# Gated sparse feed-forward block followed by a phasor linear-recurrence stack

A Trainium2 kernel in Tile, and a series of changes to it. Each change is traced through the code, then its result is given.

The kernel first splits the gate, up, down and input weights into FP16 high and low parts and builds the phase tables, then walks eight chunks of 128 time steps for two batches. For each row tile `stage0` normalises x, multiplies by the gate, up and ternary weights, zeroes the 688 smallest gate magnitudes of 1376 and writes the down-projected residual to `x1d` and its normalised halves to `xnd`. `chunk` runs four recurrent layers with both batches stacked on the 128 partitions, using VectorE scans, small matmuls and ScalarE activations, and `finish` combines the result with a final gate. If any row's fast selection missed its window, `flags` sends the whole computation through the bitwise slow path under `tc.If`. All on-chip tiles come from tagged pools, whose slot rotation and generated semaphores order the engines and the DMAs.

## The inputs

The reference program's inputs, by name, type and shape:

~~~text
L0_attn_x: float32 [2, 1024, 512]
L0_attn_w_gate: float32 [1376, 512]
L0_attn_w_up: float32 [1376, 512]
L0_attn_w_down: float32 [512, 1376]
L0_ffn_weight: float32 [512, 512]
L0_ffn_bias: float32 [512]
L1_attn_Win: float32 [64, 512]
L1_attn_bin: float32 [64]
L1_attn_ln1_w: float32 [4, 64]
L1_attn_ln1_b: float32 [4, 64]
L1_attn_phz_re: float32 [4, 64]
L1_attn_phz_im: float32 [4, 64]
L1_attn_lc_re: float32 [4, 64]
L1_attn_lc_im: float32 [4, 64]
L1_attn_sc_lin: float32 [4, 64]
L1_attn_ln2_w: float32 [4, 64]
L1_attn_ln2_b: float32 [4, 64]
L1_attn_W1: float32 [4, 256, 64]
L1_attn_b1: float32 [4, 256]
L1_attn_W2: float32 [4, 64, 256]
L1_attn_b2: float32 [4, 64]
L1_attn_lnl_w: float32 [64]
L1_attn_lnl_b: float32 [64]
L1_attn_Wout: float32 [512, 64]
L1_attn_bout: float32 [512]
L1_ffn_W: float32 [512, 512]
L1_ffn_bias: float32 [512]
L1_ffn_A: float32 [16, 16, 512]
L1_ffn_Bf: float32 [16, 512, 16]
L1_ffn_coeffs: float32 [16]
L1_ffn_scales: float32 [16]
~~~

## The kernel

This version passes the check below.

~~~python
from contextlib import ExitStack
import numpy as np
import concourse.bass as bass
import concourse.tile as tile
from concourse import bass_isa, mybir
from concourse._compat import with_exitstack
from concourse.masks import make_identity
F32 = mybir.dt.float32
F16 = mybir.dt.float16
BF16 = mybir.dt.bfloat16
I32 = mybir.dt.int32
U32 = mybir.dt.uint32
AF = mybir.ActivationFunctionType
ALU = mybir.AluOpType
AX = mybir.AxisListType
P = 128
B = 2
S = 1024
H = 512
I = 1376
NTOK = B * S
NT = NTOK // P
NC = S // P
KC = H // P
IC = 11
IPAD = IC * P
ILAST = I - (IC - 1) * P
KZERO = I // 2
D = 64
DFF = 256
NL = 4
NBLK = [(0, 512), (512, 512), (1024, 352)]
EPS = 1e-5
XS = 1024.0
WTOP = 2.0 ** 14
BIG = 1e38
ALPHA = 0.79
KAPPA = 760.0
OMEGA = 64.0
WIN = 8
CTGT = KZERO - WIN // 2
DEAD = 2.0
NCOUNT = 4
V_BIN = 0
V_LN1W, V_LN1B, V_LN2W, V_LN2B = 1, 5, 9, 13
V_SCL, V_B2 = 17, 21
V_LNLW, V_LNLB = 25, 26
V_PR, V_PI, V_LR, V_LI = 27, 31, 35, 39
V_B1 = 43
NV = 51
@with_exitstack
def recurrent_block_kernel(
    ctx: ExitStack,
    tc: tile.TileContext,
    x: bass.AP,
    wg: bass.AP,
    wu: bass.AP,
    wd: bass.AP,
    wt: bass.AP,
    win: bass.AP,
    w1: bass.AP,
    w2: bass.AP,
    wout: bass.AP,
    vecs: bass.AP,
    rows: bass.AP,
    lw: bass.AP,
    la: bass.AP,
    lb: bass.AP,
    lcs: bass.AP,
    out: bass.AP,
):
    nc = tc.nc
    V, A, G, T = nc.vector, nc.scalar, nc.gpsimd, nc.tensor
    x1d = tc.dram_tile([NTOK, H], F32, name="x1d")
    xnd = [tc.dram_tile([NTOK, H], F16, name=f"xnd{i}") for i in range(2)]
    const = ctx.enter_context(tc.tile_pool(name="const", bufs=1))
    wpool = ctx.enter_context(tc.tile_pool(name="wts", bufs=1))
    bigp = ctx.enter_context(tc.tile_pool(name="big", bufs=6))
    hp = ctx.enter_context(tc.tile_pool(name="half", bufs=2))
    xp = ctx.enter_context(tc.tile_pool(name="xp", bufs=2))
    sp = ctx.enter_context(tc.tile_pool(name="small", bufs=4))
    cp = ctx.enter_context(tc.tile_pool(name="chunk", bufs=2))
    pm = ctx.enter_context(tc.tile_pool(name="pmm", bufs=4, space=bass.MemoryType.PSUM))
    pc = ctx.enter_context(tc.tile_pool(name="pch", bufs=2, space=bass.MemoryType.PSUM))
    def bigt():
        return bigp.tile([P, I], F32, name="big", tag="big")
    def mmt():
        return pm.tile([P, 512], F32, name="mm", tag="mm")
    def cht():
        return pc.tile([P, 512], F32, name="ch", tag="ch")
    ident = const.tile([P, P], F32, name="ident")
    make_identity(nc, ident)
    cmat = const.tile([P, P], F32, name="cmat")
    V.tensor_copy(cmat, ident)
    for b in range(B):
        s_ = slice(b * D, (b + 1) * D)
        V.tensor_scalar(cmat[s_, s_], cmat[s_, s_], -1.0 / D, None, ALU.add)
    nhalf = const.tile([P, 4], F32, name="nhalf")
    G.memset(nhalf, -0.5)
    iota8 = const.tile([P, 8], F32, name="iota8")
    G.iota(iota8, [[1, 8]], base=0, channel_multiplier=0, allow_small_or_imprecise_dtypes=True)
    sgn2 = const.tile([P, 2], F32, name="sgn2")
    G.memset(sgn2[:, 0:1], 1.0)
    G.memset(sgn2[:, 1:2], -1.0)
    cva = const.tile([P, 6], F32, name="cva")
    cvb = const.tile([P, 6], F32, name="cvb")
    for c, (a_, b_) in enumerate(
        [
            (ALPHA / I, 0.0),
            (0.0, 0.0),
            ((ALPHA - OMEGA) / I, 0.0),
            (0.0, -2 * KAPPA * OMEGA),
            ((ALPHA + OMEGA) / I, 0.0),
            (0.0, 2 * KAPPA * OMEGA),
        ]
    ):
        G.memset(cva[:, c : c + 1], a_)
        G.memset(cvb[:, c : c + 1], b_)
    flags = const.tile([P, NT], F32, name="flags")
    vec = const.tile([P, NV], F32, name="vec")
    bias0 = const.tile([P, H], F32, name="bias0")
    bias1 = const.tile([P, H], F32, name="bias1")
    bout = const.tile([P, H], F32, name="bout")
    def vc(i, n=1):
        return vec[:, i : i + n]
    def load_x(row):
        t = xp.tile([P, H], F32, name="x", tag="f2", bufs=9)
        nc.sync.dma_start(out=t, in_=x[bass.ds(row, P), :])
        return t
    def tile_row(i):
        return (i % B) * S + (i // B) * P
    xtiles = {0: load_x(tile_row(0))}
    wt_raw = []
    for g in range(2):
        t = bigt()[:, 0 : 2 * H].rearrange("p (c d) -> p c d", d=H)
        nc.sync.dma_start(out=t, in_=wt[g * 2 * P : (g + 1) * 2 * P, :].rearrange("(c p) d -> p c d", p=P))
        wt_raw.append(t)
    def load_raw(dram):
        ts = []
        for k in range(KC):
            t = bigt()
            nc.sync.dma_start(out=t, in_=dram[k * P : (k + 1) * P, :])
            ts.append(t)
        return ts
    def absmax_of(name, parts):
        m = sp.tile([P, 8], F32, name="am" + name, bufs=1)
        G.memset(m, 1e-30)
        for c, ap in enumerate(parts):
            n = ap.shape[0]
            V.tensor_reduce(m[0:n, c : c + 1], ap, AX.X, ALU.max, apply_absolute_value=True)
        r = sp.tile([P, 1], F32, name="ar" + name, bufs=1)
        V.tensor_reduce(r, m, AX.X, ALU.max)
        V.tensor_scalar(r, r, 1e30, None, ALU.min)
        g = sp.tile([P, 1], F32, name="ag" + name, bufs=1)
        G.partition_all_reduce(g, r, P, bass_isa.ReduceOp.max)
        e = const.tile([P, 1], F32, name="ex" + name)
        V.tensor_scalar(e.bitcast(I32), g.bitcast(I32), 0x7F800000, None, ALU.bitwise_and)
        si = sp.tile([P, 1], F32, name="si" + name, bufs=1)
        V.tensor_scalar(si.bitcast(I32), e.bitcast(I32), -1.0, 2130706432.0, ALU.mult, ALU.add)
        sc = const.tile([P, 1], F32, name="sc" + name)
        V.tensor_scalar(sc, si, WTOP, None, ALU.mult)
        return e, si, sc
    def split_weight(dst, raw, sc, n=P):
        hi, lo = dst
        A.activation(hi, raw, AF.Copy, scale=sc[0:n])
        V.scalar_tensor_tensor(lo, raw, sc[0:n], hi, ALU.mult, ALU.subtract)
    raw_g = load_raw(wg)
    nc.sync.dma_start(out=vec, in_=vecs)
    nc.sync.dma_start(out=bias0, in_=rows[0:1, :].to_broadcast([P, H]))
    xtiles[1] = load_x(tile_row(1))
    qT = wpool.tile([P, KC, H], F16, name="qT")
    q = bigp.tile([P, 4, H], F16, name="q", tag="big")
    ident16 = const.tile([P, P], F16, name="ident16")
    V.tensor_copy(ident16, ident)
    thr = sp.tile([P, 2, 4], F32, name="thr", bufs=1)
    rs_ = sp.tile([P, 4], F32, name="rs_", bufs=1)
    for c in range(4):
        V.tensor_reduce(
            rs_[:, c : c + 1], wt_raw[c // 2][:, c % 2, :], AX.X, ALU.add, apply_absolute_value=True
        )
    V.tensor_scalar(thr[:, 0, :], rs_, 1.0 / H, 0.7, ALU.mult, ALU.mult)
    V.tensor_scalar(thr[:, 1, :], thr[:, 0, :], -1.0, None, ALU.mult)
    for c in range(4):
        wc = wt_raw[c // 2][:, c % 2, :]
        ng = hp.tile([P, H], BF16, name="ng", tag="msk", bufs=1)
        V.tensor_scalar(ng, wc, thr[:, 1, c : c + 1], None, ALU.is_lt)
        V.scalar_tensor_tensor(q[:, c, :], wc, thr[:, 0, c : c + 1], ng, ALU.is_gt, ALU.subtract)
    for k in range(KC):
        ps = pc.tile([P, 512], F16, name="chq", tag="ch")
        for c in range(4):
            T.transpose(ps[:, c * P : (c + 1) * P], q[:, c, k * P : (k + 1) * P], ident16)
        A.copy(qT[:, k, :], ps)
    wgh = wpool.tile([P, 2, KC, I], F16, name="wgh")
    wuh = wpool.tile([P, 2, KC, I], F16, name="wuh")
    wdh = wpool.tile([P, 2, IC, H], F16, name="wdh")
    eg, sgi, sg = absmax_of("g", raw_g)
    for k in range(KC):
        split_weight((wgh[:, 0, k, :], wgh[:, 1, k, :]), raw_g[k], sg)
    raw_u = load_raw(wu)
    eu, sui, su_ = absmax_of("u", raw_u)
    for k in range(KC):
        split_weight((wuh[:, 0, k, :], wuh[:, 1, k, :]), raw_u[k], su_)
    ginv = const.tile([P, 1], F32, name="ginv")
    V.tensor_scalar(ginv, eg, 1.0 / (XS * WTOP), None, ALU.mult)
    uinv = const.tile([P, 1], F32, name="uinv")
    V.tensor_scalar(uinv, sgi, 2.0 ** -29, None, ALU.mult)
    dgrp = [(2 * g, 2) for g in range(5)] + [(10, 1)]
    raw_d = []
    for c0, n in dgrp:
        t = bigt()[:, 0 : n * H].rearrange("p (c i) -> p c i", i=H)
        if c0 == IC - 1:
            t = t[0:ILAST]
        np_ = t.shape[0]
        nc.sync.dma_start(out=t, in_=wd[c0 * P : c0 * P + n * np_, :].rearrange("(c p) i -> p c i", p=np_))
        raw_d.append(t)
    ed, sdi, sd = absmax_of("d", [t.rearrange("p c i -> p (c i)") for t in raw_d])
    for (c0, n), t in zip(dgrp, raw_d):
        np_ = t.shape[0]
        split_weight((wdh[0:np_, 0, c0 : c0 + n, :], wdh[0:np_, 1, c0 : c0 + n, :]), t, sd, np_)
    dinv = const.tile([P, 1], F32, name="dinv")
    V.tensor_scalar(dinv, eg, 2.0 ** -9, None, ALU.mult)
    V.tensor_tensor(dinv, dinv, eu, ALU.mult)
    V.tensor_tensor(dinv, dinv, ed, ALU.mult)
    nc.sync.dma_start(out=bias1, in_=rows[1:2, :].to_broadcast([P, H]))
    nc.sync.dma_start(out=bout, in_=rows[2:3, :].to_broadcast([P, H]))
    w1t = wpool.tile([P, NL, DFF], F32, name="w1t")
    nc.sync.dma_start(out=w1t, in_=w1)
    w2t = wpool.tile([P, NL, 2, D], F32, name="w2t")
    nc.sync.dma_start(out=w2t, in_=w2)
    wot = wpool.tile([P, H], F32, name="wot")
    nc.sync.dma_start(out=wot, in_=wout)
    winh = wpool.tile([P, 2, KC, D], F16, name="winh")
    winr = xp.tile([P, KC, D], F32, name="winr", bufs=1)
    nc.sync.dma_start(out=winr, in_=win.rearrange("(c p) d -> p c d", p=P))
    ei, sii, si_ = absmax_of("i", [winr.rearrange("p c d -> p (c d)")])
    split_weight((winh[:, 0], winh[:, 1]), winr, si_)
    iinv = const.tile([P, 1], F32, name="iinv")
    V.tensor_scalar(iinv, ei, 1.0 / (XS * WTOP), None, ALU.mult)
    rad = const.tile([P, NL], F32, name="rad")
    tab = const.tile([P, NL, 2, P], F32, name="tab")
    st0 = const.tile([P, NL, 2], F32, name="st0")
    with tc.tile_pool(name="phz", bufs=1) as zp:
        m2 = zp.tile([P, NL], F32, name="m2")
        t2 = zp.tile([P, NL], F32, name="t2")
        hf = zp.tile([P, NL], F32, name="hf")
        zr = zp.tile([P, NL], F32, name="zr")
        ph = zp.tile([P, 2, NL], F32, name="ph")
        mx = zp.tile([P, 2, NL], F32, name="mx")
        V.tensor_scalar(mx[:, 0], vc(V_PR, NL), -1.0, None, ALU.mult)
        V.tensor_tensor(mx[:, 0], mx[:, 0], vc(V_PR, NL), ALU.max)
        V.tensor_scalar(mx[:, 1], vc(V_PI, NL), -1.0, None, ALU.mult)
        V.tensor_tensor(mx[:, 1], mx[:, 1], vc(V_PI, NL), ALU.max)
        V.tensor_tensor(mx[:, 0], mx[:, 0], mx[:, 1], ALU.max)
        V.tensor_scalar(zr, mx[:, 0], 1e-30, None, ALU.is_lt)
        V.tensor_scalar(mx[:, 0], mx[:, 0], 1e-30, None, ALU.max)
        V.reciprocal(mx[:, 1], mx[:, 0])
        V.tensor_tensor(ph[:, 0], vc(V_PR, NL), mx[:, 1], ALU.mult)
        V.tensor_tensor(ph[:, 1], vc(V_PI, NL), mx[:, 1], ALU.mult)
        V.tensor_tensor(ph[:, 0], ph[:, 0], zr, ALU.add)
        V.tensor_tensor(m2, ph[:, 0], ph[:, 0], ALU.mult)
        V.tensor_tensor(t2, ph[:, 1], ph[:, 1], ALU.mult)
        V.tensor_tensor(m2, m2, t2, ALU.add)
        G.tensor_tensor(hf, m2, nhalf, ALU.pow)
        V.tensor_tensor(tab[:, :, 0, 0], ph[:, 0], hf, ALU.mult)
        V.tensor_tensor(tab[:, :, 1, 0], ph[:, 1], hf, ALU.mult)
        V.tensor_tensor(m2, m2, hf, ALU.mult)
        V.tensor_tensor(m2, m2, mx[:, 0], ALU.mult)
        A.activation(rad, m2, AF.Tanh)
        ta = zp.tile([P, NL, P // 2], F32, name="ta")
        n = 1
        while n < P:
            cm = tab[:, :, 0, n - 1 : n].to_broadcast([P, NL, n])
            sm = tab[:, :, 1, n - 1 : n].to_broadcast([P, NL, n])
            c0, s0_ = tab[:, :, 0, 0:n], tab[:, :, 1, 0:n]
            c1, s1_ = tab[:, :, 0, n : 2 * n], tab[:, :, 1, n : 2 * n]
            G.tensor_tensor(ta[:, :, 0:n], s0_, sm, ALU.mult)
            G.tensor_tensor(c1, c0, cm, ALU.mult)
            G.tensor_tensor(c1, c1, ta[:, :, 0:n], ALU.subtract)
            G.tensor_tensor(ta[:, :, 0:n], c0, sm, ALU.mult)
            G.tensor_tensor(s1_, s0_, cm, ALU.mult)
            G.tensor_tensor(s1_, s1_, ta[:, :, 0:n], ALU.add)
            n *= 2
        V.tensor_tensor(st0[:, :, 0], vc(V_LR, NL), vc(V_SCL, NL), ALU.mult)
        V.tensor_tensor(st0[:, :, 1], vc(V_LI, NL), vc(V_SCL, NL), ALU.mult)
        V.tensor_scalar(st0[:, :, 1], st0[:, :, 1], -1.0, None, ALU.mult)
    def layernorm_split(xt, hi, lo):
        bst = sp.tile([P, 6], F32, name="bst")
        V.bn_stats(bst, xt)
        mv = sp.tile([P, 2], F32, name="mv")
        V.bn_aggr(mv, bst)
        rs = sp.tile([P, 1], F32, name="rs")
        G.tensor_scalar(rs, mv[:, 1:2], XS ** -2, EPS * XS ** -2, ALU.mult, ALU.add)
        G.tensor_tensor(rs, rs, nhalf[:, 0:1], ALU.pow)
        xn = xp.tile([P, H], F32, name="xn", tag="f2", bufs=9)
        V.tensor_scalar(xn, xt, mv[:, 0:1], rs, ALU.subtract, ALU.mult)
        A.copy(hi, xn)
        V.tensor_tensor(lo, xn, hi, ALU.subtract)
    def select_fast(v, idx):
        sm = sp.tile([P, 1], F32, name="ssum")
        return sm
    def stage0(row, flag_col, xt, slow=False):
        xh = xp.tile([P, 2, H], F16, name="xh", tag="xh")
        layernorm_split(xt, xh[:, 0], xh[:, 1])
        xT = xp.tile([P, 2, KC, P], F16, name="xT", tag="xT")
        for j in range(2):
            nc.sync.dma_start_transpose(out=xT[:, j], in_=xh[:, j])
        ps = mmt()
        for j in range(2):
            for k in range(KC):
                T.matmul(ps, lhsT=xT[:, j, k], rhs=qT[:, k, :], start=(j + k == 0), stop=(j == 1 and k == KC - 1))
        gl = xp.tile([P, H], F32, name="gl", tag="f2", bufs=9)
        V.scalar_tensor_tensor(gl, ps, 1.0 / XS, bias0, ALU.mult, ALU.add)
        A.activation(gl, gl, AF.Silu)
        def proj(wh, o, n):
            ps = mmt()
            i = 0
            for k in range(KC):
                for jx, jw in ((0, 0), (0, 1), (1, 0)):
                    T.matmul(
                        ps[:, 0:n],
                        lhsT=xT[:, jx, k],
                        rhs=wh[:, jw, k, o : o + n],
                        start=(i == 0),
                        stop=(i == 3 * KC - 1),
                    )
                    i += 1
            return ps[:, 0:n]
        s = bigt()[:, 0:I]
        v = bigt()[:, 0:I]
        u = bigt()[:, 0:I]
        for o, n in NBLK:
            A.activation(s[:, o : o + n], proj(wgh, o, n), AF.Silu, scale=ginv)
        smv = sp.tile([P, 1], F32, name="smv")
        A.activation(v, s, AF.Abs, accum_out=smv)
        for o, n in NBLK:
            V.scalar_tensor_tensor(u[:, o : o + n], proj(wuh, o, n), uinv, s[:, o : o + n], ALU.mult, ALU.mult)
        w = v
        msk = hp.tile([P, I], BF16, name="msk", tag="msk", bufs=1)
        cnt = sp.tile([P, 1], F32, name="cnt")
        jj = sp.tile([P, 1], F32, name="jj")
        if not slow:
            st = sp.tile([P, 6], F32, name="st")
            V.scalar_tensor_tensor(st, cva, smv, cvb, ALU.mult, ALU.add)
            for r in range(NCOUNT):
                junk = hp.tile([P, I], BF16, name="junk", tag="junk", bufs=1)
                sc = sp.tile([P, 1], F32, name="sc")
                A.activation(junk, v, AF.Sign, bias=st[:, 0:1], scale=-1.0, accum_out=sc)
                cl = sp.tile([P, 1], F32, name="cl")
                off = float(I - 2 * CTGT)
                V.tensor_scalar(cl, sc, -off - DEAD, -off + DEAD, ALU.max, ALU.min)
                V.tensor_tensor(st[:, 1:2], sc, cl, ALU.subtract)
                mk = sp.tile([P, 2], F32, name="mk")
                V.tensor_scalar(mk, sgn2, st[:, 1:2], 0.0, ALU.mult, ALU.is_lt)
                V.copy_predicated(
                    st[:, 2:6].rearrange("p (a b) -> p a b", b=2),
                    mk.bitcast(U32).rearrange("p (a b) -> p a b", b=1).to_broadcast([P, 2, 2]),
                    st[:, 0:2].rearrange("p (a b) -> p a b", a=1).to_broadcast([P, 2, 2]),
                )
                df = sp.tile([P, 2], F32, name="df")
                V.tensor_tensor(df, st[:, 4:6], st[:, 2:4], ALU.subtract)
                rc = sp.tile([P, 1], F32, name="rc")
                V.reciprocal(rc, df[:, 1:2])
                tt = sp.tile([P, 1], F32, name="tt")
                V.scalar_tensor_tensor(tt, df[:, 0:1], rc, st[:, 3:4], ALU.mult, ALU.mult)
                V.tensor_tensor(st[:, 0:1], st[:, 2:3], tt, ALU.subtract)
            V.tensor_scalar(msk, v, st[:, 0:1], None, ALU.is_lt, ALU.add, accum_out=cnt)
            V.tensor_scalar(jj, cnt, -1.0, float(KZERO), ALU.mult, ALU.add)
            pad = sp.tile([P, 8], F32, name="pad")
            V.tensor_scalar(pad, iota8, jj, -BIG, ALU.is_ge, ALU.mult)
            fl = sp.tile([P, 1], F32, name="fl")
            V.tensor_scalar(fl, jj, WIN / 2.0, None, ALU.subtract)
            V.tensor_tensor(flags[:, flag_col : flag_col + 1], fl, fl, ALU.mult)
            V.scalar_tensor_tensor(w, msk, -BIG, v, ALU.mult, ALU.subtract)
            m8 = sp.tile([P, 8], F32, name="m8")
            V.max(m8, w)
            V.tensor_tensor(m8, m8, pad, ALU.min)
            V.match_replace(w, m8, w, -BIG)
            V.scalar_tensor_tensor(u, w, -BIG / 2, u, ALU.is_gt, ALU.mult)
        else:
            thr_ = sp.tile([P, 1], I32, name="thr_")
            V.memset(thr_, 0)
            for bit in range(30, -1, -1):
                cand = sp.tile([P, 1], I32, name="cand")
                V.tensor_scalar(cand, thr_, 1 << bit, None, ALU.bitwise_or)
                V.tensor_scalar(msk, v, cand.bitcast(F32), None, ALU.is_lt, ALU.add, accum_out=cnt)
                ok = sp.tile([P, 1], F32, name="ok")
                V.tensor_scalar(ok, cnt, float(KZERO - 1), None, ALU.is_le)
                V.copy_predicated(thr_, ok.bitcast(U32), cand)
            tf = thr_.bitcast(F32)
            V.tensor_scalar(msk, v, tf, None, ALU.is_lt, ALU.add, accum_out=cnt)
            V.tensor_scalar(jj, cnt, -1.0, float(KZERO), ALU.mult, ALU.add)
            w = bigt()
            V.tensor_scalar(w, v, tf, None, ALU.is_equal)
            V.tensor_tensor_scan(v, w, w, 0.0, ALU.bypass, ALU.add)
            V.scalar_tensor_tensor(w, v, jj, w, ALU.is_le, ALU.mult)
            V.tensor_tensor(w, w, msk, ALU.add)
            V.scalar_tensor_tensor(u, w, 0.5, u, ALU.is_lt, ALU.mult)
        ph = hp.tile([P, 2, IPAD], F16, name="ph", tag="ph", bufs=1)
        G.memset(ph[:, :, I:IPAD], 0.0)
        A.copy(ph[:, 0, 0:I], u)
        V.tensor_tensor(ph[:, 1, 0:I], u, ph[:, 0, 0:I], ALU.subtract)
        pT = hp.tile([P, 2, IC, P], F16, name="pT", tag="pT", bufs=2)
        for j in range(2):
            nc.sync.dma_start_transpose(out=pT[:, j], in_=ph[:, j])
        ps = mmt()
        i = 0
        for c in range(IC):
            n = P if c < IC - 1 else ILAST
            for jx, jw in ((0, 0), (0, 1), (1, 0)):
                T.matmul(
                    ps,
                    lhsT=pT[0:n, jx, c],
                    rhs=wdh[0:n, jw, c, :],
                    start=(i == 0),
                    stop=(i == 3 * IC - 1),
                )
                i += 1
        x1 = xp.tile([P, H], F32, name="x1", tag="f2", bufs=9)
        V.scalar_tensor_tensor(x1, ps, dinv, gl, ALU.mult, ALU.mult)
        G.tensor_tensor(x1, x1, xt, ALU.add)
        nc.sync.dma_start(out=x1d[bass.ds(row, P), :], in_=x1)
        xh2 = xp.tile([P, 2, H], F16, name="xh", tag="xh")
        layernorm_split(x1, xh2[:, 0], xh2[:, 1])
        for j in range(2):
            nc.sync.dma_start(out=xnd[j][bass.ds(row, P), :], in_=xh2[:, j])
    hl = const.tile([P, NC, P], F32, name="hl")
    stt = const.tile([P, NL, 2], F32, name="stt")
    def load_xT(row):
        xT = cp.tile([P, 2, KC, P], F16, name="x2T", tag="x2T", bufs=2)
        for j in range(2):
            nc.sync.dma_start_transpose(out=xT[:, j], in_=xnd[j][bass.ds(row, P), :])
        return xT
    def ln_ch(h):
        cps = cht()
        T.matmul(cps[:, 0:P], lhsT=h, rhs=cmat, start=True, stop=True)
        ss = sp.tile([P, 2], F32, name="ss")
        jk = cp.tile([P, P], F32, name="jk")
        for b in range(B):
            A.activation(
                jk[:, b * D : (b + 1) * D],
                cps[:, b * D : (b + 1) * D],
                AF.Square,
                accum_out=ss[:, b : b + 1],
            )
        rs = sp.tile([P, 2], F32, name="rs2")
        G.tensor_scalar(rs, ss, 1.0 / D, EPS, ALU.mult, ALU.add)
        G.tensor_tensor(rs, rs, nhalf[:, 0:2], ALU.pow)
        xh = cp.tile([P, P], F32, name="xhat")
        V.tensor_tensor(
            xh.rearrange("p (b d) -> p b d", b=B),
            cps[:, 0:P].rearrange("p (b d) -> p b d", b=B),
            rs.rearrange("p (b o) -> p b o", o=1).to_broadcast([P, B, D]),
            ALU.mult,
        )
        tps = cht()
        T.transpose(tps[:, 0:P], xh, ident)
        return tps[:, 0:P]
    def chunk(c):
        xTs = [load_xT(b * S + c * P) for b in range(B)]
        ps = cht()
        i = 0
        for k in range(KC):
            for jx, jw in ((0, 0), (0, 1), (1, 0)):
                for b in range(B):
                    T.matmul(
                        ps[b * D : (b + 1) * D, 0:P],
                        lhsT=winh[:, jw, k, :],
                        rhs=xTs[b][:, jx, k],
                        start=(i == 0),
                        stop=(i == 3 * KC - 1),
                    )
                i += 1
        h = cp.tile([P, P], F32, name="h", tag="h", bufs=4)
        V.tensor_scalar(h, ps[:, 0:P], iinv, vc(V_BIN), ALU.mult, ALU.add)
        for l in range(NL):
            tps = ln_ch(h)
            y = cp.tile([P, P], F32, name="y")
            A.activation(y, tps, AF.Silu, bias=vc(V_LN1B + l), scale=vc(V_LN1W + l))
            ab = cp.tile([P, 2, P], F32, name="ab")
            V.scalar_tensor_tensor(
                ab,
                y.rearrange("p (o t) -> p o t", o=1).to_broadcast([P, 2, P]),
                vc(V_SCL + l),
                tab[:, l],
                ALU.mult,
                ALU.mult,
            )
            sc = cp.tile([P, 2, P], F32, name="sc2")
            src = st0 if c == 0 else stt
            for j in range(2):
                V.tensor_tensor_scan(
                    sc[:, j],
                    rad[:, l : l + 1].to_broadcast([P, P]),
                    ab[:, j],
                    src[:, l, j : j + 1],
                    ALU.mult,
                    ALU.add,
                )
            pr = ab
            V.tensor_tensor(pr, sc, tab[:, l], ALU.mult)
            if c < NC - 1:
                t2 = sp.tile([P, 2], F32, name="t2")
                e = P - 1
                G.tensor_tensor(t2[:, 0:1], tab[:, l, 0, e:], sc[:, 1, e:], ALU.mult)
                G.tensor_tensor(t2[:, 1:2], tab[:, l, 1, e:], sc[:, 0, e:], ALU.mult)
                G.tensor_tensor(stt[:, l, 1:2], t2[:, 0:1], t2[:, 1:2], ALU.subtract)
                G.tensor_tensor(stt[:, l, 0:1], pr[:, 0, e:], pr[:, 1, e:], ALU.add)
            h1 = cp.tile([P, P], F32, name="h", tag="h", bufs=4)
            V.tensor_tensor(h1, h, pr[:, 0], ALU.add)
            V.tensor_tensor(h1, h1, pr[:, 1], ALU.add)
            tps = ln_ch(h1)
            y2 = cp.tile([P, P], F32, name="y2")
            A.activation(y2, tps, AF.Identity, bias=vc(V_LN2B + l), scale=vc(V_LN2W + l))
            fps = pc.tile([P, B, 512], F32, name="ff", tag="ff", bufs=1)
            fv = fps[:, :, 0 : 2 * P].rearrange("p b (f t) -> p f b t", f=2)
            for f in range(2):
                for b in range(B):
                    T.matmul(
                        fv[:, f, b],
                        lhsT=w1t[b * D : (b + 1) * D, l, f * P : (f + 1) * P],
                        rhs=y2[b * D : (b + 1) * D, :],
                        start=True,
                        stop=True,
                    )
            a = cp.tile([P, 2, B, P], F32, name="a")
            for f in range(2):
                A.activation(a[:, f], fv[:, f], AF.Silu, bias=vc(V_B1 + 2 * l + f))
            ps2 = cht()
            for f in range(2):
                for b in range(B):
                    T.matmul(
                        ps2[b * D : (b + 1) * D, 0:P],
                        lhsT=w2t[:, l, f, :],
                        rhs=a[:, f, b],
                        start=(f == 0),
                        stop=(f == 1),
                    )
            h = cp.tile([P, P], F32, name="h", tag="h", bufs=4)
            V.scalar_tensor_tensor(h, ps2[:, 0:P], vc(V_B2 + l), h1, ALU.add, ALU.add)
        tps = ln_ch(h)
        A.activation(hl[:, c], tps, AF.Identity, bias=vc(V_LNLB), scale=vc(V_LNLW))
    def main(fast):
        for c in range(NC):
            if fast:
                for b in range(B):
                    i = B * c + b
                    if i not in xtiles:
                        xtiles[i] = load_x(tile_row(i))
                    stage0(tile_row(i), i, xtiles.pop(i))
            chunk(c)
    main(True)
    weh = wpool.tile([P, 2, KC, H], F16, name="weh")
    at = bigt()[:, 0 : 2 * H].rearrange("p (c d) -> p c d", d=H)
    nc.sync.dma_start(out=at, in_=la.rearrange("(c p) d -> p c d", p=P))
    bt = bigt()[:, 0 : 2 * H].rearrange("p (c d) -> p c d", d=H)
    nc.sync.dma_start(out=bt, in_=lb.rearrange("(c p) d -> p c d", p=P))
    ct = sp.tile([P, 2, 2], F32, name="ct", bufs=1)
    nc.sync.dma_start(out=ct, in_=lcs)
    ce = sp.tile([P, 2], F32, name="ce", bufs=1)
    V.tensor_tensor(ce, ct[:, 0], ct[:, 1], ALU.mult)
    for e in range(2):
        V.tensor_scalar(bt[:, e], bt[:, e], ce[:, e : e + 1], None, ALU.mult)
    wef = []
    for g in range(2):
        t = bigt()[:, 0 : 2 * H].rearrange("p (c d) -> p c d", d=H)
        nc.sync.dma_start(out=t, in_=lw[g * 2 * P : (g + 1) * 2 * P, :].rearrange("(c p) d -> p c d", p=P))
        wef.append(t)
    for k in range(KC):
        ps = mmt()
        for e in range(2):
            T.matmul(ps, lhsT=at[:, e, k * P : (k + 1) * P], rhs=bt[:, e], start=(e == 0), stop=(e == 1))
        wk = wef[k // 2][:, k % 2]
        V.tensor_tensor(wk, ps, wk, ALU.add)
    ee, sei, se = absmax_of("e", [t.rearrange("p c d -> p (c d)") for t in wef])
    for g in range(2):
        split_weight((weh[:, 0, 2 * g : 2 * g + 2], weh[:, 1, 2 * g : 2 * g + 2]), wef[g], se)
    einv = const.tile([P, 1], F32, name="einv")
    V.tensor_scalar(einv, ee, 1.0 / (XS * WTOP), None, ALU.mult)
    def finish(i):
        c, b = i // B, i % B
        row = tile_row(i)
        xT = load_xT(row)
        ps = mmt()
        n = 0
        for k in range(KC):
            for jx, jw in ((0, 0), (0, 1), (1, 0)):
                T.matmul(ps, lhsT=xT[:, jx, k], rhs=weh[:, jw, k], start=(n == 0), stop=(n == 3 * KC - 1))
                n += 1
        g2 = xp.tile([P, H], F32, name="g2", tag="f2", bufs=9)
        V.scalar_tensor_tensor(g2, ps, einv, bias1, ALU.mult, ALU.add)
        A.activation(g2, g2, AF.Silu)
        po = mmt()
        T.matmul(po, lhsT=hl[b * D : (b + 1) * D, c], rhs=wot[b * D : (b + 1) * D, :], start=True, stop=True)
        o = xp.tile([P, H], F32, name="o", tag="f2", bufs=9)
        V.tensor_tensor(o, po, bout, ALU.add)
        G.tensor_tensor(o, o, g2, ALU.mult)
        xr = xp.tile([P, H], F32, name="xr", tag="f2", bufs=9)
        nc.sync.dma_start(out=xr, in_=x1d[bass.ds(row, P), :])
        G.tensor_tensor(o, o, xr, ALU.add)
        nc.sync.dma_start(out=out[bass.ds(row, P), :], in_=o)
    for i in range(NT):
        finish(i)
    fm = sp.tile([P, 1], F32, name="fm", bufs=1)
    V.tensor_reduce(fm, flags, AX.X, ALU.max)
    fa = sp.tile([P, 1], F32, name="fa", bufs=1)
    G.partition_all_reduce(fa, fm, P, bass_isa.ReduceOp.max)
    fi = const.tile([P, 1], I32, name="fi")
    V.tensor_scalar(fi, fa, (WIN / 2.0) ** 2 + 0.5, None, ALU.is_gt)
    fv_ = nc.values_load(fi[0:1, 0:1], min_val=0, max_val=1)
    with tc.If(fv_ > 0):
        with tc.For_i(0, NTOK, P) as row:
            stage0(row, None, load_x(row), slow=True)
        main(False)
        for i in range(NT):
            finish(i)
_NAMES = ["x", "wg", "wu", "wd", "wt", "win", "w1", "w2", "wout", "vecs", "rows", "lw", "la", "lb", "lcs"]
def _layout(i):
    c = np.ascontiguousarray
    f = {k: np.asarray(v) for k, v in i.items()}
    def col(a):
        a = a.reshape(-1, D).T
        return np.concatenate([a, a], axis=0)
    v = f
    vecs = np.concatenate(
        [
            col(v["L1_attn_bin"]),
            col(v["L1_attn_ln1_w"]),
            col(v["L1_attn_ln1_b"]),
            col(v["L1_attn_ln2_w"]),
            col(v["L1_attn_ln2_b"]),
            col(v["L1_attn_sc_lin"]),
            col(v["L1_attn_b2"]),
            col(v["L1_attn_lnl_w"]),
            col(v["L1_attn_lnl_b"]),
            col(v["L1_attn_phz_re"]),
            col(v["L1_attn_phz_im"]),
            col(v["L1_attn_lc_re"]),
            col(v["L1_attn_lc_im"]),
            v["L1_attn_b1"].reshape(NL * 2, P).T,
        ],
        axis=1,
    )
    w1 = v["L1_attn_W1"].transpose(2, 0, 1)
    wo = v["L1_attn_Wout"].T
    return {
        "x": c(v["L0_attn_x"].reshape(NTOK, H)),
        "wg": c(v["L0_attn_w_gate"].T),
        "wu": c(v["L0_attn_w_up"].T),
        "wd": c(v["L0_attn_w_down"].T),
        "wt": c(v["L0_ffn_weight"]),
        "win": c(v["L1_attn_Win"].T),
        "w1": c(np.concatenate([w1, w1], axis=0)),
        "w2": c(v["L1_attn_W2"].reshape(NL, D, 2, P).transpose(3, 0, 2, 1)),
        "wout": c(np.concatenate([wo, wo], axis=0)),
        "vecs": c(vecs),
        "rows": c(np.stack([v["L0_ffn_bias"], v["L1_ffn_bias"], v["L1_attn_bout"]])),
        "lw": c(v["L1_ffn_W"].T),
        "la": c(v["L1_ffn_A"].reshape(256, H)),
        "lb": c(v["L1_ffn_Bf"].transpose(0, 2, 1).reshape(256, H)),
        "lcs": c(
            np.stack(
                [
                    np.repeat(v["L1_ffn_coeffs"], 16).reshape(2, P),
                    np.repeat(v["L1_ffn_scales"], 16).reshape(2, P),
                ]
            ).transpose(2, 0, 1)
        ),
    }
def kernel(**inputs):
    import concourse.bacc as bacc
    from concourse.bass_utils import run_bass_kernel_spmd
    laid = _layout(inputs)
    nc = bacc.Bacc("TRN2", target_bir_lowering=False, num_devices=1)
    arrays, args = {}, []
    for name in _NAMES:
        a = laid[name]
        arrays[f"in_{name}"] = a
        args.append(nc.dram_tensor(f"in_{name}", a.shape, mybir.dt.from_np(a.dtype), kind="ExternalInput").ap())
    args.append(nc.dram_tensor("out_x", (NTOK, H), F32, kind="ExternalOutput").ap())
    with tile.TileContext(nc) as tc:
        recurrent_block_kernel(tc, *args)
    r = run_bass_kernel_spmd(nc, [arrays], core_ids=[0])
    return np.asarray(r.results[0]["out_x"]).reshape(B, S, H)
~~~

## The check

Each version is built for the chip and then run in the instruction-level simulator with its race detector on. The run must end, and the outputs must be finite and agree with the reference within bounds. A version can fail by a data race (a PSUM bank conflict among them), a semaphore race, a deadlock, NaN or inf, wrong values, a read of memory that it has not written, or a refusal by the build. The simulator fills memory that was never written with NaN and refuses most reads of bytes that still belong to an earlier tile. Tile gives a tile its slot at its first write; tiles of one tag take their slots in the order in which the code first writes them, while other ready work may be reordered; a deadlock over slots is found when the kernel is built.

## Change 1, to the kernel above

~~~diff
--- before.py
+++ after.py
@@ -80,8 +80,8 @@
     xp = ctx.enter_context(tc.tile_pool(name="xp", bufs=2))
     sp = ctx.enter_context(tc.tile_pool(name="small", bufs=4))
     cp = ctx.enter_context(tc.tile_pool(name="chunk", bufs=2))
-    pm = ctx.enter_context(tc.tile_pool(name="pmm", bufs=4, space=bass.MemoryType.PSUM))
-    pc = ctx.enter_context(tc.tile_pool(name="pch", bufs=2, space=bass.MemoryType.PSUM))
+    pm = ctx.enter_context(tc.tile_pool(name="pmm", bufs=5, space=bass.MemoryType.PSUM))
+    pc = ctx.enter_context(tc.tile_pool(name="pch", bufs=3, space=bass.MemoryType.PSUM))
     def bigt():
         return bigp.tile([P, I], F32, name="big", tag="big")
     def mmt():
~~~

The change raises the default slot counts of the two PSUM pools, `pmm` from four to five and `pch` from two to three. Two things are to be checked: whether the `ch` tiles that `ln_ch` and `chunk` hold at once still rotate without a slot wait that never ends, and whether the slots of tags `mm`, `ch` and `ff` together fit in the PSUM banks of a partition.

In `ln_ch`, `cps = cht()` is read last by the `V.tensor_tensor` that fills `xhat`, and the transpose into `tps` needs that `xhat`. `tps` is read by one activation, into `y`, `y2` or, after the last layer, `hl`. Inside a layer the next `ch` tile, `cps` of `ln_ch(h1)` or `ps2`, is computed from that activation's output. No `ch` tile is held by a reader that needs a later `ch` tile, so three slots rotate without a wait that never ends.

The Trainium skill's page "PSUM — Partial Sum Buffer" gives a partition 8 banks of 2 KiB. An `mm` tile is 512 × 4 = 2048 B, one bank, and `bufs=5` makes five banks for `pmm`. A `ch` tile is also one bank, so three slots take three. The `ff` tile `[P, B, 512]` is 2 × 2048 = 4096 B, two banks, with `bufs=1`. `pch` therefore needs 3 + 2 = 5.

Both pools are entered on `ctx` and live to the end, so they cannot overlap. The demand is 5 + 5 = 10 banks of 8: `pmm` leaves three for a pool that needs five, and `pch` cannot be placed.

Verdict: the build refuses it.

Result: the version was refused by the build.

~~~text
ValueError: Not enough space for pool "pch" with 10 kb per partition, max_allocated=0 in MemoryType.PSUM. There was 3 banks left
  Pool allocated at kernel.py:84
  line 681, in kernel: recurrent_block_kernel(tc, *args)
~~~

## Change 2, to the kernel above

~~~diff
--- before.py
+++ after.py
@@ -7,7 +7,8 @@
 from concourse.masks import make_identity
 F32 = mybir.dt.float32
 F16 = mybir.dt.float16
-BF16 = mybir.dt.bfloat16
+I8 = mybir.dt.int8
+U8 = mybir.dt.uint8
 I32 = mybir.dt.int32
 U32 = mybir.dt.uint32
 AF = mybir.ActivationFunctionType
@@ -124,7 +125,7 @@
     def vc(i, n=1):
         return vec[:, i : i + n]
     def load_x(row):
-        t = xp.tile([P, H], F32, name="x", tag="f2", bufs=9)
+        t = xp.tile([P, H], F32, name="x", tag="x", bufs=4)
         nc.sync.dma_start(out=t, in_=x[bass.ds(row, P), :])
         return t
     def tile_row(i):
@@ -182,7 +183,7 @@
     V.tensor_scalar(thr[:, 1, :], thr[:, 0, :], -1.0, None, ALU.mult)
     for c in range(4):
         wc = wt_raw[c // 2][:, c % 2, :]
-        ng = hp.tile([P, H], BF16, name="ng", tag="msk", bufs=1)
+        ng = hp.tile([P, H], U8, name="ng", tag="msk", bufs=1)
         V.tensor_scalar(ng, wc, thr[:, 1, c : c + 1], None, ALU.is_lt)
         V.scalar_tensor_tensor(q[:, c, :], wc, thr[:, 0, c : c + 1], ng, ALU.is_gt, ALU.subtract)
     for k in range(KC):
@@ -266,7 +267,7 @@
         V.tensor_tensor(m2, m2, hf, ALU.mult)
         V.tensor_tensor(m2, m2, mx[:, 0], ALU.mult)
         A.activation(rad, m2, AF.Tanh)
-        ta = zp.tile([P, NL, P // 2], F32, name="ta")
+        ta = cp.tile([P, NL, P // 2], F32, name="ta", tag="ab")
         n = 1
         while n < P:
             cm = tab[:, :, 0, n - 1 : n].to_broadcast([P, NL, n])
@@ -291,7 +292,7 @@
         rs = sp.tile([P, 1], F32, name="rs")
         G.tensor_scalar(rs, mv[:, 1:2], XS ** -2, EPS * XS ** -2, ALU.mult, ALU.add)
         G.tensor_tensor(rs, rs, nhalf[:, 0:1], ALU.pow)
-        xn = xp.tile([P, H], F32, name="xn", tag="f2", bufs=9)
+        xn = xp.tile([P, H], F32, name="xn", tag="xn", bufs=2)
         V.tensor_scalar(xn, xt, mv[:, 0:1], rs, ALU.subtract, ALU.mult)
         A.copy(hi, xn)
         V.tensor_tensor(lo, xn, hi, ALU.subtract)
@@ -308,7 +309,7 @@
         for j in range(2):
             for k in range(KC):
                 T.matmul(ps, lhsT=xT[:, j, k], rhs=qT[:, k, :], start=(j + k == 0), stop=(j == 1 and k == KC - 1))
-        gl = xp.tile([P, H], F32, name="gl", tag="f2", bufs=9)
+        gl = xp.tile([P, H], F32, name="gl", tag="gl", bufs=3)
         V.scalar_tensor_tensor(gl, ps, 1.0 / XS, bias0, ALU.mult, ALU.add)
         A.activation(gl, gl, AF.Silu)
         def proj(wh, o, n):
@@ -335,14 +336,14 @@
         for o, n in NBLK:
             V.scalar_tensor_tensor(u[:, o : o + n], proj(wuh, o, n), uinv, s[:, o : o + n], ALU.mult, ALU.mult)
         w = v
-        msk = hp.tile([P, I], BF16, name="msk", tag="msk", bufs=1)
+        msk = hp.tile([P, I], U8, name="msk", tag="msk", bufs=1)
         cnt = sp.tile([P, 1], F32, name="cnt")
         jj = sp.tile([P, 1], F32, name="jj")
         if not slow:
             st = sp.tile([P, 6], F32, name="st")
             V.scalar_tensor_tensor(st, cva, smv, cvb, ALU.mult, ALU.add)
             for r in range(NCOUNT):
-                junk = hp.tile([P, I], BF16, name="junk", tag="junk", bufs=1)
+                junk = hp.tile([P, I], I8, name="junk", tag="junk", bufs=1)
                 sc = sp.tile([P, 1], F32, name="sc")
                 A.activation(junk, v, AF.Sign, bias=st[:, 0:1], scale=-1.0, accum_out=sc)
                 cl = sp.tile([P, 1], F32, name="cl")
@@ -391,7 +392,7 @@
             V.tensor_scalar(jj, cnt, -1.0, float(KZERO), ALU.mult, ALU.add)
             w = bigt()
             V.tensor_scalar(w, v, tf, None, ALU.is_equal)
-            V.tensor_tensor_scan(v, w, w, 0.0, ALU.bypass, ALU.add)
+            V.tensor_tensor_scan(v, w, w, 0.0, ALU.add, ALU.max)
             V.scalar_tensor_tensor(w, v, jj, w, ALU.is_le, ALU.mult)
             V.tensor_tensor(w, w, msk, ALU.add)
             V.scalar_tensor_tensor(u, w, 0.5, u, ALU.is_lt, ALU.mult)
@@ -399,7 +400,7 @@
         G.memset(ph[:, :, I:IPAD], 0.0)
         A.copy(ph[:, 0, 0:I], u)
         V.tensor_tensor(ph[:, 1, 0:I], u, ph[:, 0, 0:I], ALU.subtract)
-        pT = hp.tile([P, 2, IC, P], F16, name="pT", tag="pT", bufs=2)
+        pT = hp.tile([P, 2, IC, P], F16, name="pT", tag="pT", bufs=1)
         for j in range(2):
             nc.sync.dma_start_transpose(out=pT[:, j], in_=ph[:, j])
         ps = mmt()
@@ -415,7 +416,7 @@
                     stop=(i == 3 * IC - 1),
                 )
                 i += 1
-        x1 = xp.tile([P, H], F32, name="x1", tag="f2", bufs=9)
+        x1 = xp.tile([P, H], F32, name="x1", tag="x1", bufs=2)
         V.scalar_tensor_tensor(x1, ps, dinv, gl, ALU.mult, ALU.mult)
         G.tensor_tensor(x1, x1, xt, ALU.add)
         nc.sync.dma_start(out=x1d[bass.ds(row, P), :], in_=x1)
@@ -586,15 +587,15 @@
             for jx, jw in ((0, 0), (0, 1), (1, 0)):
                 T.matmul(ps, lhsT=xT[:, jx, k], rhs=weh[:, jw, k], start=(n == 0), stop=(n == 3 * KC - 1))
                 n += 1
-        g2 = xp.tile([P, H], F32, name="g2", tag="f2", bufs=9)
+        g2 = xp.tile([P, H], F32, name="g2", tag="fin", bufs=3)
         V.scalar_tensor_tensor(g2, ps, einv, bias1, ALU.mult, ALU.add)
         A.activation(g2, g2, AF.Silu)
         po = mmt()
         T.matmul(po, lhsT=hl[b * D : (b + 1) * D, c], rhs=wot[b * D : (b + 1) * D, :], start=True, stop=True)
-        o = xp.tile([P, H], F32, name="o", tag="f2", bufs=9)
+        o = xp.tile([P, H], F32, name="o", tag="fin", bufs=3)
         V.tensor_tensor(o, po, bout, ALU.add)
         G.tensor_tensor(o, o, g2, ALU.mult)
-        xr = xp.tile([P, H], F32, name="xr", tag="f2", bufs=9)
+        xr = xp.tile([P, H], F32, name="xr", tag="fin", bufs=3)
         nc.sync.dma_start(out=xr, in_=x1d[bass.ds(row, P), :])
         G.tensor_tensor(o, o, xr, ALU.add)
         nc.sync.dma_start(out=out[bass.ds(row, P), :], in_=o)
~~~

The change stores `ng`, `msk` and `junk` in one byte, splits tag `f2` into `x`, `xn`, `gl`, `x1` and `fin`, moves `ta` to tag `ab`, halves `pT` and rewrites the scan's operators. Two things are to be checked: whether the retagged pools fit in SBUF with enough slots for every live tile, and whether the one-byte tiles and `ALU.add, ALU.max` scan keep the same values.

Bytes per partition, tiles rounded to 32: `msk` and `junk` take 1,376 each, `ph` and the single `pT` 5,632 each, so `half` is 14,016. `xp` holds 4 + 2 + 3 + 2 + 3 slots of 2,048, `winr` 1,024, `xh` and `xT` 4,096 each: 37,888. With `const` 16,672, `wts` 88,064, `big` 33,024, `small` 3,648, `chunk` 18,432 and `phz` 192 the sum is 211,936, under about 208 KiB.

`finish` holds `g2`, `o` and `xr` at once, which is three `fin` slots. A stage holds one `x`, `gl` and `x1`, and the `wdh` matmuls end `pT`. `ta` fills one 1,024 B `ab` slot until n = 64. Outside the three `fin` tiles of one `finish`, which have a slot each, no reader of a retagged tile or of `pT` needs a later tile of its tag, so their slots come free.

`is_lt` gives 0 or 1 and Sign gives -1, 0 or 1, exact in U8 and I8; the counts go to separate F32 tiles through `accum_out`. VectorE converts integer operands to FP32, so `ALU.subtract` with `ng` still gives -1. The scan starts at 0.0 with `w` 0 or 1, so max(state + w, w) is state + w, the running count that is compared with `jj`.

Verdict: it passes the check.

Result: the version passed the check.

## Change 3, on top of change 2

~~~diff
--- before.py
+++ after.py
@@ -231,7 +231,7 @@
     wot = wpool.tile([P, H], F32, name="wot")
     nc.sync.dma_start(out=wot, in_=wout)
     winh = wpool.tile([P, 2, KC, D], F16, name="winh")
-    winr = xp.tile([P, KC, D], F32, name="winr", bufs=1)
+    winr = xp.tile([P, KC, D], F32, name="winr", tag="x1", bufs=2)
     nc.sync.dma_start(out=winr, in_=win.rearrange("(c p) d -> p c d", p=P))
     ei, sii, si_ = absmax_of("i", [winr.rearrange("p c d -> p (c d)")])
     split_weight((winh[:, 0], winh[:, 1]), winr, si_)
@@ -309,7 +309,7 @@
         for j in range(2):
             for k in range(KC):
                 T.matmul(ps, lhsT=xT[:, j, k], rhs=qT[:, k, :], start=(j + k == 0), stop=(j == 1 and k == KC - 1))
-        gl = xp.tile([P, H], F32, name="gl", tag="gl", bufs=3)
+        gl = xp.tile([P, H], F32, name="gl", tag="f2", bufs=9)
         V.scalar_tensor_tensor(gl, ps, 1.0 / XS, bias0, ALU.mult, ALU.add)
         A.activation(gl, gl, AF.Silu)
         def proj(wh, o, n):
~~~

The change lets `winr` share tag `x1` with two slots and puts `gl` in tag `f2` with nine slots. Two things are to be checked: whether the SBUF pools still fit in a partition with `f2` at nine slots beside `x`, `xn`, `x1` and `fin`, and whether `winr` is read for the last time before its `x1` slot passes to a later tile.

In `xp` the request of `gl` becomes `tag="f2", bufs=9`, nine slots of 512 × 4 = 2,048 B, or 18,432 B. Beside it stand `x` with 8,192, `xn` 4,096, `x1` 4,096, `fin` 6,144, `xh` 4,096 and `xT` 4,096, so `xp` is 49,152 B. The other pools entered before `chunk` are `const` 16,672, `wts` 88,064, `big` 33,024, `half` 14,016 and `small` 3,648. Together that is 204,576 B.

The Trainium skill's page "SBUF — State Buffer" leaves about 208 KiB of a partition, 212,992 B, after the DMA scratch. No more than 8,416 B remain. `chunk` needs `x2T` 4,096, `a` 4,096, `h`, `ab` and `sc2` 2,048 each, and `jk`, `xhat`, `y` and `y2` 1,024 each: 18,432 B. It cannot be placed.

`winr` is 1,024 B inside a 2,048 B `x1` slot, and its last readers, the two instructions of `split_weight`, wait on no `x1` tile of `stage0`. That place holds; the build stops on the space for `chunk`.

Verdict: the build refuses it.

Result: the version was refused by the build.

~~~text
ValueError: Not enough space for pool "chunk" with 18 kb per partition, max_allocated=0 in MemoryType.SB. There was 8.0625 kb per partition left
  Pool allocated at kernel.py:83
  line 682, in kernel: recurrent_block_kernel(tc, *args)
~~~

## Change 4, to the kernel above

~~~diff
--- before.py
+++ after.py
@@ -266,7 +266,7 @@
         V.tensor_tensor(m2, m2, hf, ALU.mult)
         V.tensor_tensor(m2, m2, mx[:, 0], ALU.mult)
         A.activation(rad, m2, AF.Tanh)
-        ta = zp.tile([P, NL, P // 2], F32, name="ta")
+        ta = cp.tile([P, NL, P // 2], F32, name="ta", tag="ab")
         n = 1
         while n < P:
             cm = tab[:, :, 0, n - 1 : n].to_broadcast([P, NL, n])
@@ -291,7 +291,7 @@
         rs = sp.tile([P, 1], F32, name="rs")
         G.tensor_scalar(rs, mv[:, 1:2], XS ** -2, EPS * XS ** -2, ALU.mult, ALU.add)
         G.tensor_tensor(rs, rs, nhalf[:, 0:1], ALU.pow)
-        xn = xp.tile([P, H], F32, name="xn", tag="f2", bufs=9)
+        xn = xp.tile([P, H], F32, name="xn", tag="xn", bufs=2)
         V.tensor_scalar(xn, xt, mv[:, 0:1], rs, ALU.subtract, ALU.mult)
         A.copy(hi, xn)
         V.tensor_tensor(lo, xn, hi, ALU.subtract)
~~~

The change takes `ta` from the `phz` pool into tag `ab` of `chunk`, and gives `xn` its own tag with two slots while `f2` keeps nine. Two things are to be checked: whether the `ab` slot that `ta` holds is released after the doubling loop for the tiles of `chunk`, and whether all SBUF pools fit in a partition with the two `xn` slots added.

`ta` is `[P, NL, P // 2]` in F32, 4 × 64 × 4 = 1,024 B, the size of an `ab` tile `[P, 2, P]`. Its first write is `G.tensor_tensor(ta[:, :, 0:n], s0_, sm, ALU.mult)` at n = 1, and its last read is the `ALU.add` into `s1_` at n = 64. None of these instructions needs an `ab` tile of `chunk`, so the slot is released after the loop, and tag `ab` stays at 2 × 1,024 B.

`load_x`, `gl`, `x1`, `g2`, `o` and `xr` still request `f2`, so its 9 × 2,048 = 18,432 B remain. The new tag `xn` adds 2 × 2,048 = 4,096 B. With `winr` 1,024, `xh` 4,096 and `xT` 4,096, `xp` is 31,744 B. Adding `const` 16,672, `wts` 88,064, `big` 33,024, `half` 22,400 and `small` 3,648 gives 195,552 B.

A partition offers about 224 - 16 = 208 KiB, so about 17,300 B are left. The tags of `chunk` sum to 18,432 B. All these pools live on `ctx` together, and `chunk` does not fit.

Verdict: the build refuses it.

Result: the version was refused by the build.

~~~text
ValueError: Not enough space for pool "chunk" with 18 kb per partition, max_allocated=0 in MemoryType.SB. There was 16.875 kb per partition left
  Pool allocated at kernel.py:82
  line 681, in kernel: recurrent_block_kernel(tc, *args)
~~~

## Change 5, on top of change 2

~~~diff
--- before.py
+++ after.py
@@ -231,7 +231,7 @@
     wot = wpool.tile([P, H], F32, name="wot")
     nc.sync.dma_start(out=wot, in_=wout)
     winh = wpool.tile([P, 2, KC, D], F16, name="winh")
-    winr = xp.tile([P, KC, D], F32, name="winr", bufs=1)
+    winr = xp.tile([P, KC, D], F32, name="winr", tag="x1", bufs=2)
     nc.sync.dma_start(out=winr, in_=win.rearrange("(c p) d -> p c d", p=P))
     ei, sii, si_ = absmax_of("i", [winr.rearrange("p c d -> p (c d)")])
     split_weight((winh[:, 0], winh[:, 1]), winr, si_)
~~~

The change moves `winr` from a single slot of its own to tag `x1`, whose two slots it shares with the `x1` tiles of `stage0`. Two things are to be checked: whether every read of `winr` by `absmax_of` and `split_weight` precedes the reuse of its slot, and whether `x1` slots sized to the larger tile leave `winr` and the SBUF total in bounds.

`winr` is first written by its DMA, then read by the `V.tensor_reduce` in `absmax_of("i", ...)` and by the `A.activation` and `V.scalar_tensor_tensor` of `split_weight`. Those instructions fill `m` and `winh` and need no `x1` tile of `stage0`. Tag `x1` is first written in code order: `winr`, then `x1` of the first `stage0`, for which the other slot is free, then `x1` of the second. That third tile may have to wait for a released slot. The slot of `winr` needs only the three reads, and the slot of the first `x1` needs only its store and `layernorm_split`. Neither waits on the third tile, so no circle forms and no read of `winr` is overtaken.

An `x1` tile is 512 × 4 = 2,048 B and `winr` is 4 × 64 × 4 = 1,024 B, so it lies inside the slot. `xp` loses the separate 1,024 B and becomes 36,864 B. With `const` 16,672, `wts` 88,064, `big` 33,024, `half` 14,016, `small` 3,648, `chunk` 18,432 and `phz` 192, the sum is 210,912 B, below about 208 KiB.

Verdict: it passes the check.

Result: the version passed the check.

## Change 6, on top of change 5

~~~diff
--- before.py
+++ after.py
@@ -400,7 +400,7 @@
         G.memset(ph[:, :, I:IPAD], 0.0)
         A.copy(ph[:, 0, 0:I], u)
         V.tensor_tensor(ph[:, 1, 0:I], u, ph[:, 0, 0:I], ALU.subtract)
-        pT = hp.tile([P, 2, IC, P], F16, name="pT", tag="pT", bufs=1)
+        pT = hp.tile([P, 2, IC, P], F16, name="pT", tag="pT", bufs=2)
         for j in range(2):
             nc.sync.dma_start_transpose(out=pT[:, j], in_=ph[:, j])
         ps = mmt()
@@ -416,7 +416,7 @@
                     stop=(i == 3 * IC - 1),
                 )
                 i += 1
-        x1 = xp.tile([P, H], F32, name="x1", tag="x1", bufs=2)
+        x1 = xp.tile([P, H], F32, name="x1", tag="f2", bufs=9)
         V.scalar_tensor_tensor(x1, ps, dinv, gl, ALU.mult, ALU.mult)
         G.tensor_tensor(x1, x1, xt, ALU.add)
         nc.sync.dma_start(out=x1d[bass.ds(row, P), :], in_=x1)
~~~

The change gives `pT` a second slot and moves the `x1` tile of `stage0` to tag `f2` with nine slots, leaving tag `x1` to `winr`. Two things are to be checked: whether each `x1` tile keeps its slot until its store and `layernorm_split` have read it, and whether the SBUF pools fit in a partition with the added `pT` and `f2` slots.

An `x1` tile is written by `V.scalar_tensor_tensor(x1, ps, dinv, gl, ALU.mult, ALU.mult)` and updated by the `G.tensor_tensor` that adds `xt`. It is then read by the store to `x1d` and by `bn_stats` and `tensor_scalar` in `layernorm_split`. The slot is released only after those accesses, and each stage makes one such tile for nine slots. None of the readers needs a later `f2` tile, so the first place holds.

The bytes are counted per partition. `half` is `msk` 1,376, `junk` 1,376, `ph` 5,632 and two `pT` slots of 5,632: 19,648. In `xp`, `f2` is 9 × 2,048 = 18,432, and tag `x1`, now holding only `winr`, is 2 × 1,024 = 2,048. With `x` 8,192, `xn` 4,096, `gl` 6,144, `fin` 6,144, `xh` 4,096 and `xT` 4,096, `xp` is 53,248.

With `const` 16,672, `wts` 88,064 and `big` 33,024, the pools up to `xp` take 210,656 B of about 208 KiB. About 2,200 B remain, while `small` needs 22 tags of 4 × 32 B and 26 of 32 B, or 3,648 B. `small` cannot be placed, and `chunk` after it has no room either.

Verdict: the build refuses it.

Result: the version was refused by the build.

~~~text
ValueError: Not enough space for pool "small" with 3.5625 kb per partition, max_allocated=0 in MemoryType.SB. There was 2.125 kb per partition left
  Pool allocated at kernel.py:82
  line 682, in kernel: recurrent_block_kernel(tc, *args)
~~~
